# A change to a kernel

A Trainium2 kernel in raw Bass. Each change is traced through the code before it is run; then its result is given, and at the end why.

## The inputs

The reference program's inputs, by name, type and shape:

~~~text
x: float32 [8, 256, 256]
ctx_1024: float32 [8, 256, 256]
L0_xattn_Wq: float32 [256, 256]
L0_xattn_bq: float32 [256]
L0_xattn_Wk: float32 [256, 256]
L0_xattn_bk: float32 [256]
L0_xattn_Wv: float32 [256, 256]
L0_xattn_bv: float32 [256]
L0_xattn_Wo: float32 [256, 256]
L0_xattn_bo: float32 [256]
L0_ffn_router_w1: float32 [256, 128]
L0_ffn_router_w2: float32 [128, 16]
L0_ffn_w1: float32 [16, 256, 512]
L0_ffn_w2: float32 [16, 256, 512]
L0_ffn_w3: float32 [16, 512, 256]
L1_xattn_Wq: float32 [1024, 256]
L1_xattn_bq: float32 [1024]
L1_xattn_Wk: float32 [1024, 256]
L1_xattn_bk: float32 [1024]
L1_xattn_Wv: float32 [1024, 256]
L1_xattn_bv: float32 [1024]
L1_xattn_Wo: float32 [256, 1024]
L1_ffn_router_w: float32 [8, 256]
L1_ffn_w1: float32 [256, 3072]
L1_ffn_w2: float32 [3072, 256]
L2_ffn_ln_gamma: float32 [256]
L2_ffn_ln_beta: float32 [256]
L2_ffn_fc1_q: int32 [256, 1024]
L2_ffn_fc1_scales: float32 [2, 1024]
L2_ffn_fc1_bias: float32 [1024]
L2_ffn_fc2_q: int32 [1024, 256]
L2_ffn_fc2_scales: float32 [8, 256]
L2_ffn_fc2_bias: float32 [256]
L3_xattn_in_proj_weight: float32 [768, 256]
L3_xattn_in_proj_bias: float32 [768]
L3_xattn_out_proj_weight: float32 [256, 256]
L3_xattn_out_proj_bias: float32 [256]
L3_ffn_weight: float32 [256, 256]
L3_ffn_bias: float32 [256]
~~~

## The kernel

This version passes the check below. Parts that the changes do not touch are left out, as marked.

~~~python
from contextlib import ExitStack
import concourse.bass as bass
from concourse import mybir
P = 128
F32 = mybir.dt.float32
F32R = mybir.dt.float32r
I32 = mybir.dt.int32
U32 = mybir.dt.uint32
ALU = mybir.AluOpType
ACT = mybir.ActivationFunctionType
AX = mybir.AxisListType
B, S, D = 8, 256, 256
TILES = B * S // P
KC = D // P
TB = S // P
EPS = 1e-5
BANK = 512
def first(n):
    return isinstance(n, int) and n == 0
def after(engine, sem, n):
    if not (isinstance(n, int) and n <= 0):
        engine.wait_ge(sem, n)
class Chip:
    pass
def norm_stats(nc, dve, src, sem, buf, tile0, n, count, at=0):
    for j in range(n):
        last = nc.vector.bn_stats(buf.stats[:, at + j, :], src[:, tile0 + j, :])
# ... lines 28 to 31 left out
        last = nc.vector.bn_aggr(buf.mv[:, at + j, :], buf.stats[:, at + j, :])
    last.then_inc(sem["aggr"], 1)
    dve.wait_ge(sem["aggr"], count + 1)
    nc.vector.tensor_tensor(buf.veps[:, at:at + n], buf.veps[:, at:at + n], buf.mv[:, at:at + n, 1], ALU.add).then_inc(sem["veps"], 1)
def norm_rstd(nc, pool, chip, sem, buf, n, count, at=0):
    pool.wait_ge(sem["veps"], count + 1)
    nc.gpsimd.tensor_tensor(buf.rstd[:, at:at + n], buf.veps[:, at:at + n], chip.minus_half[:, 0:n], ALU.pow).then_inc(sem["rstd"], 1)
def norm_apply(nc, dve, src, sem, buf, tile0, n, count, out, sem_out, at=0):
    dve.wait_ge(sem["rstd"], count + 1)
    for j in range(n):
        last = nc.vector.tensor_scalar(out[:, j, :], src[:, tile0 + j, :], buf.mv[:, at + j, 0:1], buf.rstd[:, at + j:at + j + 1],
                                       ALU.subtract, ALU.mult)
    last.then_inc(sem_out, 1)
def early_norms(nc):
    at = -(-nc.sbuf_base // 32) * 32
    buf, words = Bufs(), 0
    for name, shape in (("stats", [P, TILES, 6]), ("mv", [P, TILES, 2]), ("veps", [P, TILES]), ("rstd", [P, TILES]), ("hn", [P, TILES, D])):
        size = 1
        for n in shape[1:]:
            size *= n
        alias = nc.alloc_sbuf_tensor_at(f"early_{name}", shape, F32, offset=at + 4 * words)
        if name == "stats":
            buf.stats = alias
        elif name == "mv":
            buf.mv = alias
        elif name == "veps":
            buf.veps = alias
        elif name == "rstd":
            buf.rstd = alias
        else:
            buf.hn = alias
        words += size
    buf.words = words
    return buf
def early_stats(nc, dve, chip, sem, g):
    norm_stats(nc, dve, chip.x, sem, chip.early, g * GT, GT, g, g * GT)
def early_rstd(nc, pool, chip, sem, g):
    norm_rstd(nc, pool, chip, sem, chip.early, GT, g, g * GT)
def early_apply(nc, dve, chip, sem, g):
    norm_apply(nc, dve, chip.x, sem, chip.early, g * GT, GT, g, chip.early.hn[:, g * GT:(g + 1) * GT, :], sem["hn"], g * GT)
def stage_semaphores(nc, chip, stage, names):
    sems = {name: nc.alloc_semaphore(name=f"{stage}_{name}") for name in names.split()}
    chip.sems.this_stage += sems.values()
    return sems
class SemaphoreReuse:
    def __init__(self):
        self.last_stage, self.this_stage = [], []
    def next_stage(self):
        self.last_stage, self.this_stage = self.this_stage, []
    def clear_last_stage(self, nc):
        if self.last_stage:
            nc.clear_and_free_semaphores(self.last_stage)
class Bufs:
    pass
def norm_buffers(nc, ctx, stage, n):
    buf = Bufs()
    buf.stats = ctx.enter_context(nc.sbuf_tensor(f"{stage}_stats", [P, n, 6], F32))
    buf.mv = ctx.enter_context(nc.sbuf_tensor(f"{stage}_mv", [P, n, 2], F32))
    buf.veps = ctx.enter_context(nc.sbuf_tensor(f"{stage}_veps", [P, n], F32))
    buf.rstd = ctx.enter_context(nc.sbuf_tensor(f"{stage}_rstd", [P, n], F32))
    return buf
def wide_front(nc, chip, ctx, stage):
    p = Bufs()
    p.at = (nc.sbuf_usable_end - 3 * 4 * KC * S) // 32 * 32
    p.ctxT, p.ctx_hi, p.ctx_lo = (nc.alloc_sbuf_tensor_at(f"{stage}_{name}", [P, KC, S], dt, offset=p.at + 4 * KC * S * i)
                                  for i, (name, dt) in enumerate((("ctxT", F32), ("ctx_hi", F32R), ("ctx_lo", F32R))))
    p.sem = {name: nc.alloc_semaphore(name=f"{stage}_{name}") for name in "ctx ctx_hi ctx_lo ahead".split()}
    p.rounds = [("k", 0), ("v", 0), ("v", 1), ("k", 1), ("v", 2), ("v", 3)]
    p.banks = [ctx.enter_context(nc.psum_tensor(f"{stage}_bank{i}", [P, BANK], F32)) for i in range(6)]
    return p
def head_attention(nc, chip, stage, w, prefetch, p):
    H, HD = 16, 64
    SCALE = HD ** -0.5
    E = H * HD
    NCH = E // P
    HPC = P // HD
    NU = NCH * TB
    NB = 2
    NPROB = 4
    NPB = 2
    LAG = 3
# ... lines 113 to 119 stand in the diff
    FIRST_STEP = {("q", 1): 0, ("k", 2): 1, ("q", 2): 2, ("k", 3): 3, ("q", 3): 4}
    first_rounds = early + list(FIRST_STEP)
    OUT_STEP = LAG + 2
    CTX_STEP = LAG + 3
    OUT = len(rounds) % NPB
    PER = [len(rounds[k::NPB]) for k in range(NPB)]
    FEWER = [len(rounds[k::NPB]) - len(first_rounds[k::NPB]) for k in range(NPB)]
    def unit(u):
        c, qt = divmod(u, TB)
        return c, (2 * c, 2 * c + 1), qt
    def rows(h):
        return (slice(0, HD), slice(HD, P)) if h % 2 == 0 else (slice(HD, P), slice(0, HD))
    COPIES = {"k": 6, "q": 4}
    def rounds_at(s, b, more, delay=0):
        if first(b):
            own = [name for name in first_rounds if name in FIRST_STEP and FIRST_STEP[name] + delay == s]
        else:
            own = [name for name in rounds if STEP[name] + delay == NU + s]
        return [(name, b) for name in own] + [(name, b + 1) for name in rounds if more and STEP[name] + delay == s]
    with ExitStack() as ctx:
        def sb(name, shape, dt=F32):
            return ctx.enter_context(nc.sbuf_tensor(f"{stage}_{name}", shape, dt))
        def pb(name, shape):
            return ctx.enter_context(nc.psum_tensor(f"{stage}_{name}", shape, F32))
        nb = norm_buffers(nc, ctx, stage, TB)
        hn = sb("hn", [P, TB, D])
        hT_hi, hT_lo = sb("hT_hi", [P, KC, S], F32R), sb("hT_lo", [P, KC, S], F32R)
        ctxT, ctx_hi, ctx_lo = p.ctxT, p.ctx_hi, p.ctx_lo
        fresh = {what: [sb(f"{what}_fresh_{n}", [P, CPR, S], F32R) for n in ("hi", "lo")] for what in "kq"}
        k_hi = sb("k_hi", [P, H, S], F32R)
        k_lo = sb("k_lo", [P, H, S], F32R)
        q2 = sb("q2", [P, H, S], F32R)
        vb = sb("vb", [P, TB, E])
        prob = sb("prob", [P, NPROB, 2, S])
        probT = sb("probT", [P, 2, KC, 2, S])
        oT_hi = sb("oT_hi", [P, NCH, TB, P], F32R)
        oT_lo_late = sb("oT_lo", [P, NCH - w.oT_early, TB, P], F32R)
        nmax = sb("nmax", [P, NPROB, 2])
        rsum = sb("rsum", [P, NPROB, 2])
        rinv = sb("rinv", [P, NPROB, 2])
        ps_score = [p.banks[i][:, :].rearrange("p (i s) -> p i s", i=2) for i in range(NB)]
        ps_T = [p.banks[2 + i][:, :].rearrange("p (k i s) -> p k i s", k=KC, i=2) for i in range(2)]
        ps_o = [p.banks[4 + i][:, 0:S] for i in range(2)]
        ps_p = [pb(f"proj{i}", [P, BANK]) for i in range(NPB)]
        ahead = dict(zip(p.rounds, (p.banks[i] for i in (2, 3, 4, 5, 0, 1))))
        assert nc.sbuf_base <= p.at
        sb("first_context", [P, (nc.sbuf_usable_end - nc.sbuf_base) // 4 - 8])
        sem = stage_semaphores(nc, chip, stage,
                   "stats aggr veps rstd hn zeros proj0 proj1 out hT_hi hT_lo k_hi k_lo "
                   "q_hi q_lo vb score nmax prob rinv probn T probT pv oT oT_lo Wo_hi Wo_lo xadd wload x x_rest "
                   "k_placed0 k_placed1 k_placed2 k_placed3 q_placed0 q_placed1 q_placed2 q_placed3 e_stats e_aggr e_veps e_rstd e_hn")
        chip.sems.this_stage += p.sem.values()
        sem.update(p.sem)
        e_sem = {name: sem["e_" + name] for name in "stats aggr veps rstd hn".split()}
        weights = {"k": (w.WkT, w.Wk_hi, w.Wk_lo), "q": (w.WqT, w.Wq_hi, w.Wq_lo), "v": (w.WvT, w.Wv_hi, w.Wv_lo)}
        proj = (sem["proj0"], sem["proj1"])
        def order(f):
            return first_rounds if first(f) else rounds
        def bank(f, name):
            if first(f) and name in ahead:
                return ahead[name]
            return ps_p[order(f).index(name) % NPB]
        def projected(f, name):
            if first(f) and name in ahead:
                return sem["ahead"], p.rounds.index(name) + 1
            r = order(f).index(name)
            return proj[r % NPB], f * PER[r % NPB] + r // NPB + 1 - (0 if first(f) else FEWER[r % NPB])
        def placed(f, what, i):
            return sem[f"{what}_placed{i}"], 16 * COPIES[what] * (f + 1)
        def consumed(f, name):
            if name == "hT":
                return sem["hT_lo"], f + 1
            what, i = name
            if what == "v":
                return sem["vb"], f * NV + i + 1
            return sem[what + "_lo"], f * NCH + (i + 1) * CPR
        def oT_lo(c):
            return w.oT_lo[c] if c < w.oT_early else oT_lo_late[:, c - w.oT_early, :, :]
        block = ctx.enter_context(nc.Block())
        @block.sync
        def _(sp):
            def context(f):
                if not first(f):
# ... lines 203 to 209 left out
            def place(f, what, i, parts=("hi", "lo")):
                sp.wait_ge(sem[what + "_lo"], f * NCH + (i + 1) * CPR)
# ... lines 212 to 218 left out
            def places(b, more, part=None):
                for s in range(NU):
# ... lines 221 to 223 left out
                    if s == LAG + 2 and part is not None:
# ... lines 225 to 229 left out
            place(0, "k", 1)
            places(0, True)
            n = prefetch.beside(sp, sem["wload"])
            for b in range(1, B - 1):
                places(b, True, b - 1 if b - 1 < prefetch.early_parts else None)
            n += prefetch.early_parts
            places(B - 1, False)
            sp.wait_ge(sem["vb"], B * NV)
            n += prefetch.behind(sp, sem["wload"])
            sp.wait_ge(sem["wload"], 16 * n)
        @block.tensor
        def _(pe):
            def claim(f, name):
                r = order(f).index(name)
                if r >= NPB:
                    pe.wait_ge(*consumed(f, order(f)[r - NPB]))
                elif not first(f):
                    last_of_bank = order(f - 1)[r::NPB][-1]
                    pe.wait_ge(*consumed(f - 1, last_of_bank))
                    if r == OUT:
                        after(pe, sem["xadd"], f - 1)
                return ps_p[r % NPB]
            def front(f, name):
                if name == "hT":
                    pe.wait_ge(sem["hn"], f + 1)
                else:
                    if name == ("k", 0) or first(f) and name == ("k", 2):
                        pe.wait_ge(sem["ctx_lo"], f + 1)
                    if name == ("q", 0):
                        pe.wait_ge(sem["hT_lo"], f + 1)
                    W, W_hi, W_lo = weights[name[0]]
                ps = claim(f, name)
                if name == "hT":
                    for j in range(TB):
                        for kc in range(KC):
                            last = nc.tensor.transpose(ps[:, kc * S + j * P:kc * S + (j + 1) * P],
                                                       hn[:, j, kc * P:(kc + 1) * P], chip.ident[:, :])
                elif name[0] == "v":
                    half, j = divmod(name[1], TB)
                    passes = [(c, wt, kc) for c, wt in ((ctx_hi, W_hi), (ctx_hi, W_lo), (ctx_lo, W_hi)) for kc in range(KC)]
                    for n, (c, wt, kc) in enumerate(passes):
                        last = nc.tensor.matmul(ps[:, :], c[:, kc, j * P:(j + 1) * P], wt[:, kc, half * BANK:(half + 1) * BANK],
                                                start=(n == 0), stop=(n == len(passes) - 1))
                else:
                    hi, lo = (ctx_hi, ctx_lo) if name[0] == "k" else (hT_hi, hT_lo)
                    passes = [(wt, x, kc) for wt, x in ((W_hi, hi), (W_hi, lo), (W_lo, hi)) for kc in range(KC)]
                    for o in range(CPR):
                        c = name[1] * CPR + o
                        for n, (wt, x, kc) in enumerate(passes):
                            last = nc.tensor.matmul(ps[:, o * S:(o + 1) * S], wt[:, kc, c * P:(c + 1) * P], x[:, kc, :],
                                                    start=(n == 0), stop=(n == len(passes) - 1))
                last.then_inc(projected(f, name)[0], 1)
            def scores(b, u):
                c, hh, qt = unit(u)
                if qt == 0 and c % CPR == 0:
                    pe.wait_ge(*placed(b, "k", c // CPR))
                    pe.wait_ge(*placed(b, "q", c // CPR))
                after(pe, sem["prob"], b * NU + u + 1 - NB)
                for i in range(2):
                    q = q2[:, hh[i], qt * P:(qt + 1) * P]
                    nc.tensor.matmul(ps_score[u % NB][:, i, :], q, k_hi[:, hh[i], :], start=True, stop=False)
                    last = nc.tensor.matmul(ps_score[u % NB][:, i, :], q, k_lo[:, hh[i], :], start=False, stop=True)
                last.then_inc(sem["score"], 1)
            def transposes(b, u):
                pe.wait_ge(sem["probn"], b * NU + u + 1)
                after(pe, sem["probT"], b * NU + u - 1)
                for i in range(2):
                    for kc in range(KC):
                        last = nc.tensor.transpose(ps_T[u % 2][:, kc, i, :], prob[:, u % NPROB, i, kc * P:(kc + 1) * P], chip.ident[:, :])
                last.then_inc(sem["T"], 1)
            def weighted_values(b, c):
                if c % (NCH // 2) == 0:
                    pe.wait_ge(sem["vb"], b * NV + (1 if c == 0 else 2) * TB)
                if first(b) and c == 1:
                    pe.wait_ge(*consumed(0, ("k", 1)))
                pe.wait_ge(sem["probT"], b * NU + TB * (c + 1))
                after(pe, sem["oT_lo"], b * NCH + c - 1)
                for kc in range(KC):
                    for i in range(2):
                        at = (2 * c + i) * HD
# ... lines 310 to 329 stand in the diff
                    if s >= LAG:
# ... lines 331 to 338 stand in the diff
                        weighted_values(b - 1, (NU + s - LAG) // TB - 1)
                    for name, f in rounds_at(s, b, more):
                        front(f, name)
            for name in early:
                front(0, name)
            pe.wait_ge(sem["zeros"], 2)
            pe.wait_ge(sem["vb"], NV)
            pe.wait_ge(*consumed(0, ("k", 0)))
            batch(0, True)
            with pe.Fori(1, B - 1) as b:
                batch(b, True)
            batch(B - 1, False)
            for u in range(NU - LAG, NU + 1):
                if u < NU:
                    transposes(B - 1, u)
                if u % TB == 0:
                    weighted_values(B - 1, u // TB - 1)
            output(B - 1)
        @block.vector
        def _(dve):
            def context_low(f):
                dve.wait_ge(sem["ctx_hi"], f + 1)
                nc.vector.tensor_tensor(ctx_lo[:, :, :], ctxT[:, :, :], ctx_hi[:, :, :].bitcast(F32), ALU.subtract).then_inc(sem["ctx_lo"], 1)
            def hT_low(f):
                dve.wait_ge(sem["hT_hi"], f + 1)
                nc.vector.tensor_tensor(hT_lo[:, :, :], bank(f, "hT")[:, :].rearrange("p (k s) -> p k s", k=KC), hT_hi[:, :, :].bitcast(F32),
                                        ALU.subtract).then_inc(sem["hT_lo"], 1)
            def low_part(what, f, c):
                if c % CPR == 0:
                    dve.wait_ge(sem[what + "_hi"], f * NCH + c + CPR)
                ps, o = bank(f, (what, c // CPR)), c % CPR
                (hi, lo), bias = fresh[what], (w.bk if what == "k" else w.bq)
                nc.vector.scalar_tensor_tensor(lo[:, o, :], ps[:, o * S:(o + 1) * S], bias[:, c:c + 1], hi[:, o, :].bitcast(F32),
                                               ALU.add, ALU.subtract).then_inc(sem[what + "_lo"], 1)
            def place_v(f, i):
                dve.wait_ge(*projected(f, ("v", i)))
                half, j = divmod(i, TB)
                at = slice(half * BANK, (half + 1) * BANK)
                nc.vector.tensor_copy(vb[:, j, at], bank(f, ("v", i))[:, :]).then_inc(sem["vb"], 1)
            def read_round(f, name):
                if name == "hT":
                    hT_low(f)
                elif name[0] == "v":
                    place_v(f, name[1])
                else:
                    for c in range(name[1] * CPR, (name[1] + 1) * CPR):
                        low_part(name[0], f, c)
            def largest(b, u):
                dve.wait_ge(sem["score"], b * NU + u + 1)
                nc.vector.tensor_reduce(nmax[:, u % NPROB, :], ps_score[u % NB][:, :, :], AX.X, ALU.max, negate=True).then_inc(sem["nmax"], 1)
            def normalise(b, u):
                dve.wait_ge(sem["prob"], b * NU + u + 1)
                nc.vector.reciprocal(rinv[:, u % NPROB, :], rsum[:, u % NPROB, :]).then_inc(sem["rinv"], 1)
                dve.wait_ge(sem["rinv"], b * NU + u + 1)
                for i in range(2):
                    last = nc.vector.tensor_scalar(prob[:, u % NPROB, i, :], prob[:, u % NPROB, i, :], rinv[:, u % NPROB, i:i + 1], None, ALU.mult)
                last.then_inc(sem["probn"], 1)
            def low_output(b, c):
                dve.wait_ge(sem["oT"], b * NCH + c + 1)
                nc.vector.scalar_tensor_tensor(oT_lo(c), ps_o[c % 2][:, :].rearrange("p (q s) -> p q s", q=TB), w.bv[:, c:c + 1], oT_hi[:, c, :, :].bitcast(F32),
                                               ALU.add, ALU.subtract).then_inc(sem["oT_lo"], 1)
            def add(b):
                dve.wait_ge(sem["out"], b + 1)
                xt = chip.x[:, bass.ds(b * TB, TB), :]
                nc.vector.tensor_tensor(xt, xt, ps_p[OUT][:, :].rearrange("p (j d) -> p j d", j=TB), ALU.add).then_inc(sem["xadd"], 1)
            def batch(b, more):
                for s in range(NU):
                    largest(b, s)
                    for name, f in rounds_at(s, b, more, delay=1):
                        read_round(f, name)
                    if s >= 1:
# ... lines 410 to 416 stand in the diff
                    if more and s == 0:
                        if first(b):
                            for back in chip.x_back[1:]:
                                dve.wait_ge(back, 16)
# ... lines 421 to 427 stand in the diff
                            dve.wait_ge(*placed(B - 1, what, NKQ - 1))
                        early_stats(nc, dve, chip, e_sem, 0)
                    if not more and s == NU - 1:
                        early_apply(nc, dve, chip, e_sem, 0)
                    if more and s == CTX_STEP:
                        context_low(b + 1)
            dve.wait_ge(chip.x_back[0], 16)
            norm_stats(nc, dve, chip.x, sem, nb, 0, TB, 0)
            read_round(0, ("k", 0))
            norm_apply(nc, dve, chip.x, sem, nb, 0, TB, 0, hn, sem["hn"])
            for name in [*early, ("k", 1)]:
                read_round(0, name)
            batch(0, True)
            with dve.Fori(1, B - 1) as b:
                batch(b, True)
            batch(B - 1, False)
            normalise(B - 1, NU - 1)
            for s in range(NU, NU + LAG + 2):
                if (s - 1 - LAG) % TB == 0:
                    low_output(B - 1, (s - 1 - LAG) // TB - 1)
                if s == NU + 1:
                    early_stats(nc, dve, chip, e_sem, 1)
            early_apply(nc, dve, chip, e_sem, 1)
            for g in range(2, chip.early_groups):
                early_stats(nc, dve, chip, e_sem, g)
                early_apply(nc, dve, chip, e_sem, g)
            add(B - 1)
        @block.scalar
        def _(act):
            def context_high(f):
                act.wait_ge(sem["ctx"], 16 * KC * (f + 1))
                if not first(f):
                    act.wait_ge(*projected(f - 1, ("v", NV - 1)))
                nc.scalar.copy(ctx_hi[:, :, :], ctxT[:, :, :]).then_inc(sem["ctx_hi"], 1)
            def hT_high(f):
                act.wait_ge(*projected(f, "hT"))
                nc.scalar.copy(hT_hi[:, :, :], bank(f, "hT")[:, :].rearrange("p (k s) -> p k s", k=KC)).then_inc(sem["hT_hi"], 1)
            def high_part(what, f, c):
                act.wait_ge(*projected(f, (what, c // CPR)))
                ps, o = bank(f, (what, c // CPR)), c % CPR
                if o == 0:
                    if c > 0:
                        act.wait_ge(*placed(f, what, c // CPR - 1))
                    elif not first(f):
                        act.wait_ge(*placed(f - 1, what, NKQ - 1))
                hi, bias = fresh[what][0], (w.bk if what == "k" else w.bq)
                nc.scalar.activation(hi[:, o, :], ps[:, o * S:(o + 1) * S], ACT.Identity, bias=bias[:, c:c + 1]).then_inc(sem[what + "_hi"], 1)
            def read_round(f, name):
                if name == "hT":
                    hT_high(f)
                elif name[0] in "kq":
                    for c in range(name[1] * CPR, (name[1] + 1) * CPR):
                        high_part(name[0], f, c)
            def exponentials(b, u):
                act.wait_ge(sem["nmax"], b * NU + u + 1)
                for i in range(2):
                    last = nc.scalar.activation(prob[:, u % NPROB, i, :], ps_score[u % NB][:, i, :], ACT.Exp,
                                                bias=nmax[:, u % NPROB, i:i + 1], accum_out=rsum[:, u % NPROB, i:i + 1])
                last.then_inc(sem["prob"], 1)
            def keep_probT(b, u):
                c, hh, qt = unit(u)
                act.wait_ge(sem["T"], b * NU + u + 1)
                if qt == 0:
                    after(act, sem["pv"], b * NCH + c - 1)
                nc.scalar.copy(probT[:, c % 2, :, :, qt * P:(qt + 1) * P], ps_T[u % 2][:, :, :, :]).then_inc(sem["probT"], 1)
            def keep_output(b, c):
                act.wait_ge(sem["pv"], b * NCH + c + 1)
                nc.scalar.activation(oT_hi[:, c, :, :], ps_o[c % 2][:, :].rearrange("p (q s) -> p q s", q=TB), ACT.Identity,
                                     bias=w.bv[:, c:c + 1]).then_inc(sem["oT"], 1)
            def batch(b, more):
                for s in range(NU):
                    for name, f in rounds_at(s, b, more, delay=1):
                        read_round(f, name)
                    if s >= LAG:
                        keep_probT(b, s - LAG)
# ... lines 503 to 509 stand in the diff
                    if more and s == CTX_STEP:
                        context_high(b + 1)
            def zeros(h):
                own, other = rows(h)
                finite = chip.ident[other, :].unsqueeze(1).unsqueeze(1).to_broadcast([HD, NCH, KC, P])
                nc.scalar.activation(k_lo[other, :, :].rearrange("p (c h) (a b) -> p c h a b", h=2, b=P)[:, :, h, :, :], finite, ACT.Copy,
                                     scale=0.0).then_inc(sem["zeros"], 1)
            def place_first_queries():
                act.wait_ge(sem["q_hi"], CPR)
                for half in range(2):
                    own, other = rows(half)
                    act.dma_start(q2[own, slice(half, 2 * CPR, 2), :].bitcast(F32),
                                  fresh["q"][0][own, :, :].bitcast(F32)).then_inc(placed(0, "q", 0)[0], 16)
            def keep_first_v(i):
                act.wait_ge(*projected(0, ("v", i)))
                half, j = divmod(i, TB)
                nc.scalar.copy(vb[:, j, half * BANK:(half + 1) * BANK], bank(0, ("v", i))[:, :]).then_inc(sem["vb"], 1)
            read_round(0, ("k", 0))
            zeros(0)
            keep_first_v(0)
            read_round(0, "hT")
            for i in range(1, NV):
                keep_first_v(i)
            read_round(0, ("q", 0))
            place_first_queries()
            zeros(1)
            read_round(0, ("k", 1))
            batch(0, True)
            with act.Fori(1, B - 1) as b:
                batch(b, True)
            batch(B - 1, False)
            for u in range(NU - LAG, NU + 1):
                if u < NU:
                    keep_probT(B - 1, u)
                if u % TB == 0:
                    keep_output(B - 1, u // TB - 1)
        @block.gpsimd
        def _(pool):
            chip.sems.clear_last_stage(nc)
            norm_rstd(nc, pool, chip, sem, nb, TB, 0)
            norm_rstd(nc, pool, chip, sem, nb, TB, 1)
            nc.gpsimd.tensor_copy(w.Wo_hi, w.WoT).then_inc(sem["Wo_hi"], 1)
            pool.wait_ge(sem["Wo_hi"], 1)
            nc.gpsimd.tensor_tensor(w.Wo_lo, w.WoT, w.Wo_hi.bitcast(F32), ALU.subtract).then_inc(sem["Wo_lo"], 1)
            with pool.Fori(2, B) as f:
                norm_rstd(nc, pool, chip, sem, nb, TB, f)
            for g in range(chip.early_groups):
                early_rstd(nc, pool, chip, e_sem, g)
def narrow_head_attention(nc, chip, stage, w, prefetch, late=(), x_rest=(), linear=None, out=None, start=(), ready=None):
    H, HD = 16, 16
    SCALE = HD ** -0.5
    E = H * HD
    NCH = E // P
    NPAIR = H // 2
    NT = B * NPAIR
    PPU = 4
    NUNIT = NT // PPU
    UPB = NPAIR // PPU
    PPG = 2
    NG = NT // PPG
    GPB = NPAIR // PPG
    RING = 4
    NPT = 4
    NO = 4
    NV = 3
    NPROJ = 3
    LAG = 7
    HALF = 64
    K1, K2 = 3 * HD, 3 * HD + 2
    STRIP = 2 * HD
    STATS, APPLY, CTX = -14, -13, -9
    FIRST = STATS
    if ready:
        FIRST = 0
    EVENTS = []
    for f in range(B):
        EVENTS += [(8 * f - 10, 0, "hT", f), (8 * f - 8, 0, "q", f), (8 * f - 6 if f != 0 else -12, 0, "k", f),
                   (8 * f - 2 if f != 0 else -6, 1, "v", f), (8 * f + 20, 3, "out", f)]
    for u in range(NUNIT):
        EVENTS += [(4 * u + 4, 2, "mT", u), (4 * u + LAG + 6, 2, "OT", u), (4 * u + LAG + 8, 2, "BT", u)]
# ... lines 590 to 616 left out
    def group_at(s):
        n, odd = divmod(s - LAG - PPG, PPG)
        return n if not odd and 0 <= n < NG else None
    with ExitStack() as ctx:
# ... lines 621 to 628 left out
        else:
# ... lines 630 to 635 left out
            k_hi, k_lo, q_hi, q_lo = (sb(n, [P, NCH, S], F32R) for n in ("k_hi", "k_lo", "q_hi", "q_lo"))
# ... lines 637 to 643 left out
        oT = sb("oT", [P, NCH, TB, P])
# ... lines 645 to 655 left out
        names = ("stats aggr veps rstd hn ones bq W_hi W_lo ctx ctx_hi ctx_lo xbias wload late x_next x_rest "
                 "row_of_ones ka_ones x_first ident k_raw q_raw v_raw consts hTp qp kp vp mTp OTp BTp outp hT_hi hT_lo q_hi q_lo k_hi k_lo vb m_hi m_lo rinv on oT xadd "
# ... lines 658 to 662 left out
        sem = {**stage_semaphores(nc, chip, stage, " ".join(name for name in names.split() if name not in made)), **made}
# ... lines 664 to 666 left out
        consumed = {"hT": "hT_lo", "q": "q_lo", "k": "k_lo", "v": "vb", "mT": "m_lo", "OT": "on", "BT": "oT", "out": "xadd", "XT": "kept", "lin": "l_xadd"}
# ... lines 668 to 720 left out
        def _(pe):
            def project(kind, n):
                if BEFORE[kind, n] is not None:
                    was, m = BEFORE[kind, n]
                    pe.wait_ge(sem[consumed[was]], m + 1)
# ... lines 726 to 734 left out
                elif kind in "qkv":
# ... lines 736 to 750 left out
                elif kind == "mT":
                    pe.wait_ge(sem["nmax"], 2 * PPU * (n + 1))
                    for qt in range(TB):
                        last = nc.tensor.transpose(ps[0:2 * PPU, qt * P:(qt + 1) * P], nmax[:, n % 2, qt, :], chip.ident[:, :])
                elif kind == "OT":
                    pe.wait_ge(sem["osb"], 2 * (n + 1))
                    for qt in range(TB):
                        for g in range(2):
                            at = (qt * 2 + g) * P
                            last = nc.tensor.transpose(ps[:, at:at + P], osb[:, (2 * n + g) % NO, qt * P:(qt + 1) * P], chip.ident[:, :])
                elif kind == "BT":
                    pe.wait_ge(sem["on"], n + 1)
                    for qt in range(TB):
                        last = nc.tensor.transpose(ps[:, qt * P:(qt + 1) * P], on[:, n % 2, qt, :], chip.ident[:, :])
                elif kind == "XT":
# ... lines 766 to 769 left out
                elif kind == "lin":
# ... lines 771 to 774 left out
                else:
                    if n == 0 and late:
                        pe.wait_ge(sem["late"], 16 * len(late))
                    pe.wait_ge(sem["oT"], NCH * (n + 1))
                    for qt in range(TB):
                        for c in range(NCH):
                            last = nc.tensor.matmul(ps[:, qt * D:(qt + 1) * D], oT[:, c, qt, :], w.WoT[:, c, :], start=(c == 0), stop=(c == NCH - 1))
# ... lines 782 to 824 left out
            for T in range(FIRST, LAST):
                t = T - LAG
# ... lines 827 to 833 left out
        def _(dve):
# ... lines 835 to 844 left out
                nc.vector.tensor_tensor(hT_lo[:, :, :], bank("hT", f)[:, :].rearrange("p (k s) -> p k s", k=KC),
                                        hT_hi[:, :, :].bitcast(F32), ALU.subtract).then_inc(sem["hT_lo"], 1)
            def low_part(kind, f):
# ... lines 848 to 852 left out
                for c in range(NCH):
# ... lines 854 to 875 left out
            def add(b):
# ... lines 877 to 880 left out
                nc.vector.tensor_tensor(xt, xt, bank("out", b)[:, :].rearrange("p (j d) -> p j d", j=TB), ALU.add).then_inc(sem["xadd"], 1)
            def read_round(kind, n):
                if kind == "hT":
                    hT_low(n)
                elif kind in "qk":
                    low_part(kind, n)
                elif kind == "mT":
                    maxima_low(n)
                elif kind == "OT":
                    normalise(n)
                elif kind == "out":
                    add(n)
                elif kind == "lin":
# ... lines 894 to 899 left out
            def quantise(i, k):
                src = (linear.W if i == 0 else l_hn[:, :, :]).rearrange("p j (n k) -> p j n k", k=BLOCK)
                blocks = lambda ap: ap.rearrange("p (j n) -> p j n", j=TB)
                if k == 0 and i > 0:
                    dve.wait_ge(sem["xadd"], i)
                    norm_stats(nc, dve, chip.x, l_sem, lb, (i - 1) * TB, TB, i - 1)
                elif k == 2 and i == B:
                    dve.wait_ge(sem["v"], i)
                    norm_apply(nc, dve, chip.x, l_sem, lb, (i - 1) * TB, TB, i - 1, l_hn, sem["l_hn"])
                elif k == 3:
# ... lines 910 to 917 left out
                elif k == 4:
# ... lines 919 to 923 left out
                elif k == 5:
# ... lines 925 to 929 left out
                elif k == 6:
# ... lines 931 to 934 left out
                elif k == 7:
# ... lines 936 to 939 left out
                elif k == 8 and i == B:
# ... lines 941 to 986 left out
        def _(act):
# ... lines 988 to 1002 left out
                nc.scalar.copy(hT_hi[:, :, :], bank("hT", f)[:, :].rearrange("p (k s) -> p k s", k=KC)).then_inc(sem["hT_hi"], 1)
            def high_part(kind, f):
# ... lines 1005 to 1009 left out
                for c in range(NCH):
# ... lines 1011 to 1042 left out
            def keep_output(n):
                act.wait_ge(sem["pv"], n + 1)
                after(act, sem["OTp"], (n - NO) // 2 + 1)
                nc.scalar.copy(osb[:, n % NO, :], ps_o[:, :]).then_inc(sem["osb"], 1)
# ... lines 1047 to 1050 left out
            def read_round(kind, n):
                if kind == "hT":
                    hT_high(n)
                elif kind in "qk":
                    high_part(kind, n)
                elif kind == "v":
                    keep_v(n)
                elif kind == "mT":
                    maxima_high(n)
                elif kind == "BT":
                    keep_oT(n)
                elif kind == "XT":
# ... lines 1063 to 1074 left out
            for T in range(FIRST, LAST + 1):
                t = T - LAG
# ... lines 1077 to 1099 left out
                if group_at(T - 1) is not None:
                    keep_output(group_at(T - 1))
# ... lines 1102 to 1172 left out
def expert_choice_ffn(nc, chip, stage, w, prefetch, heads, p):
# ... lines 1174 to 1181 left out
    with ExitStack() as ctx:
# ... lines 1183 to 1189 left out
        hT = sb("hT", [P, KC, B * S])
# ... lines 1191 to 1216 left out
        sem = stage_semaphores(nc, chip, stage,
                   "stats aggr veps rstd hn hTp hT hidden routerT logit top next nmax exp slotp slot "
                   "saved x_saved heads_hi heads_lo rows_due gathered0 gathered1 rowsTp rowsT up gate y y_hi y_lo rowsT_lo W_hi W_lo down weighted added wload raw")
# ... lines 1220 to 1250 left out
        def _(pe):
# ... lines 1252 to 1255 left out
                    after(pe, sem["hT"], (g - 1) * KC + kc + 1)
# ... lines 1257 to 1260 left out
                pe.wait_ge(sem["hT"], (g + 1) * KC)
# ... lines 1262 to 1354 left out
            for name, ps in zip(p.rounds, ahead):
# ... lines 1356 to 1470 left out
                    nc.scalar.copy(hT[:, kc, g * GN:(g + 1) * GN], ps_T[kc][:, :]).then_inc(sem["hT"], 1)
# ... lines 1472 to 1579 left out
def context_attention(nc, chip, stage, prefetch, w, q):
    with ExitStack() as ctx:
# ... lines 1582 to 1587 left out
        hT = sb("hT", [P, KC, S])
# ... lines 1589 to 1599 left out
        sem = stage_semaphores(nc, chip, stage, "stats aggr veps rstd hn hTp hT score nmax prob T probT rinv out xadd ctxT ctxr wload raw shared paired taken")
# ... lines 1601 to 1603 left out
        def _(sp):
# ... lines 1605 to 1613 left out
            for f in range(B):
                context(f)
                if f == B - 4:
                    raw = prefetch.first(sp, sem["raw"])
# ... lines 1618 to 1623 left out
        def _(pe):
            def transpose_h(f):
                pe.wait_ge(sem["hn"], f + 1)
                after(pe, sem["hT"], f)
# ... lines 1628 to 1631 left out
            def scores(f):
                pe.wait_ge(sem["ctxT"], 16 * KC * (f + 1))
                pe.wait_ge(sem["hT"], f + 1)
                after(pe, sem["prob"], f - 1)
                for qt in range(TB):
                    for kc in range(KC):
                        last = nc.tensor.matmul(ps_s[f % 2][:, qt, :], hT[:, kc, qt * P:(qt + 1) * P], ctxT[:, kc, bass.ds(f * S, S)],
                                                start=(kc == 0), stop=(kc == KC - 1))
                last.then_inc(sem["score"], 1)
            def transpose_prob(b):
                pe.wait_ge(sem["prob"], b + 1)
                after(pe, sem["probT"], b)
                for qt in range(TB):
                    for kc in range(KC):
                        last = nc.tensor.transpose(ps_T[:, kc, qt, :], prob[:, qt, kc * P:(kc + 1) * P], chip.ident[:, :])
                last.then_inc(sem["T"], 1)
            def values(b):
                pe.wait_ge(sem["ctxr"], 16 * (b + 1))
                pe.wait_ge(sem["probT"], b + 1)
                after(pe, sem["xadd"], b)
                for qt in range(TB):
                    for kc in range(KC):
                        last = nc.tensor.matmul(ps_o[:, qt, :], probT[:, kc, qt, :], ctxr[:, b * TB + kc, :], start=(kc == 0), stop=(kc == KC - 1))
# ... lines 1655 to 1668 left out
        def _(dve):
# ... lines 1670 to 1693 left out
            def invert(b):
                dve.wait_ge(sem["prob"], b + 1)
                after(dve, sem["xadd"], b)
                nc.vector.reciprocal(rinv[:, :], rsum[:, :]).then_inc(sem["rinv"], 1)
            def add(b):
# ... lines 1699 to 1703 left out
                last.then_inc(sem["xadd"], 1)
# ... lines 1705 to 1738 left out
        def _(act):
# ... lines 1740 to 1748 left out
                nc.scalar.mul(hT[:, :, :], ps_h[:, :, :], float(D) ** -0.5).then_inc(sem["hT"], 1)
            def keep_prob(b):
# ... lines 1751 to 1753 left out
                for qt in range(TB):
                    last = nc.scalar.activation(prob[:, qt, :], ps_s[b % 2][:, qt, :], ACT.Exp, bias=nmax[:, qt:qt + 1],
                                                accum_out=rsum[:, qt:qt + 1])
# ... lines 1757 to 1797 left out
def quantised_front(nc, chip, ctx, stage, w):
# ... lines 1799 to 1812 left out
    q.hT = sb("hT", [P, KC, GN])
# ... lines 1814 to 1818 left out
    q.sem = semaphores(stage, "stats aggr veps rstd hn hTp hT hT_hi hT_lo dequant W_hi W_lo half_b2 up y y_hi y_lo down hb xres xadd wload")
    sa, sem = q.sa, q.sem
# ... lines 1821 to 1823 left out
            after(pe, sem["hT"], g * KC + kc + 1 - KC)
# ... lines 1825 to 1853 left out
                                 scale=w.gamma[:, kc:kc + 1]).then_inc(sem["hT"], 1)
        for kc in range(KC):
            act.wait_ge(sem["hT"], g * KC + kc + 1)
# ... lines 1857 to 1860 left out
def narrow_front(nc, chip, stage, w, even, even_parts, odd_parts):
    p = Bufs()
    E, NCH, RING, PPU, HD, HALF = D, D // P, 4, 4, 16, 64
# ... lines 1864 to 1882 left out
    sem = {name: nc.alloc_semaphore(name=f"{stage}_{name}")
           for name in ("stats aggr veps rstd hn hTp hT_hi hT_lo bq W_hi W_lo ctx ctx_hi ctx_lo row_of_ones ka_ones "
                        "kp k_hi k_lo qp q_hi q_lo qrow0 qrow1 qrow2 qrow3 krow0 krow1 krow2 krow3").split()}
    p.sem = sem
# ... lines 1887 to 1952 left out
    def high_part(act, kind, ps):
# ... lines 1954 to 1957 left out
        for c in range(NCH):
            last = nc.scalar.activation(hi[:, c, :], ps[:, c * S:(c + 1) * S], ACT.Identity, bias=bias[:, c:c + 1])
        last.then_inc(sem[kind + "_hi"], 1)
    def low_part(dve, kind, ps):
# ... lines 1962 to 1965 left out
        for c in range(NCH):
# ... lines 1967 to 1980 left out
def quantised_ffn(nc, chip, stage, w, prefetch, q, p):
# ... lines 1982 to 1984 left out
    with ExitStack() as ctx:
# ... lines 1986 to 1989 left out
        na, h, hT_hi, hT_lo, sa, sem = q.na, q.h, q.hT_hi, q.hT_lo, q.sa, q.sem
# ... lines 1991 to 2016 left out
        def _(pe):
# ... lines 2018 to 2026 left out
            def down(g):
                for t in range(GT):
                    if t % 2 == 0:
                        after(pe, sem["xadd"], g * 2 + t // 2 - 1)
# ... lines 2031 to 2056 left out
        def _(dve):
# ... lines 2058 to 2060 left out
            def add(g):
                dve.wait_ge(sem["xres"], g + 1)
                for i in range(2):
                    dve.wait_ge(sem["down"], g * 2 + i + 1)
                    xt = chip.x[:, bass.ds(g * GT + 2 * i, 2), :]
                    nc.vector.scalar_tensor_tensor(xt, ps_z[i][:, :, :], 0.5, xt, ALU.mult, ALU.add).then_inc(sem["xadd"], 1)
            nc.vector.tensor_scalar(half_b2[:, :], w.b2, 0.5, None, ALU.mult).then_inc(sem["half_b2"], 1)
            def group(g):
# ... lines 2069 to 2071 left out
                elif g == 2:
                    steps = {1: lambda: p.low_part(dve, "q", ps_p[0]), 3: lambda: batch_stats(2), 5: lambda: p.apply(dve, 2), 6: lambda: batch_stats(3)}
                elif g == 3:
# ... lines 2075 to 2096 left out
            def batch_stats(f):
                dve.wait_ge(sem["xadd"], f + 1)
# ... lines 2099 to 2151 left out
def top2_experts(nc, chip, stage, w, prefetch):
    WIDTHS = [256] * 4 + [512] * 4
# ... lines 2154 to 2156 left out
    NCH = sum(WIDTHS) // P
# ... lines 2158 to 2165 left out
    with ExitStack() as ctx:
# ... lines 2167 to 2173 left out
        hT = chip.spare_words.rearrange("p (q k s) -> p q k s", q=2, k=KC)
        W2_hi = sb("W2_hi", [P, NCH * D], F32R)
# ... lines 2176 to 2219 left out
        sem = stage_semaphores(nc, chip, stage,
                   "consts late cleared stats aggr veps rstd hn saved hTp hT routed score top both rank W_hi W_lo col pair rows table "
                   "gathered0 gathered1 gathered2 gathered3 gathered4 gathered5 hT_last scoreT scorep rowsTp rowsT rowsT_lo up relu sq yTp y_hi y_lo down z")
# ... lines 2223 to 2258 left out
                    after(pe, sem["hT"], (g - 1) * KC + kc + 1)
# ... lines 2260 to 2264 left out
                    pe.wait_ge(sem["hT"], (g + 1) * KC)
                else:
                    pe.wait_ge(sem["hT"], g * KC + 1)
# ... lines 2268 to 2478 left out
                    nc.scalar.copy(hT[:, g % 2, kc, :], ps_T[kc][:, :]).then_inc(sem["hT"], 1)
# ... lines 2480 to 2554 left out
def load_heads(a, prefix, E, at, parts, high=None):
# ... lines 2556 to 2571 left out
    if not narrow:
        w.Wq_hi, w.Wk_hi, w.Wv_hi = three(high)
        chunks = lambda words: words.rearrange("p (c d) -> p c d", c=n)
        w.Wo_lo, w.Wo_hi = chunks(parts[:, 3 * KC * E:3 * KC * E + n * D]), chunks(high[:, 5 * KC * E:5 * KC * E + n * D])
        bare = parts[:, 3 * KC * E + n * D:]
        w.oT_lo = [bare[:, i:i + D].rearrange("p (q s) -> p q s", q=TB) for i in (*range(0, E, D), E + 32)]
        w.oT_early = len(w.oT_lo)
# ... lines 2579 to 2582 left out
    def fetch(sp, sem, late=True):
# ... lines 2584 to 2590 left out
def load_quantised(a, at, parts):
# ... lines 2592 to 2604 left out
    prefetch.first = lambda sp, sem: fetch(sp, sem, [(w.q1, a["L2_q1"].rearrange("(k p) f -> p k f", p=P)), (w.s1, a["L2_s1"].partition_broadcast(P)),
# ... lines 2606 to 2798 left out
~~~

## The check

Each version is built for the chip and then run in the instruction-level simulator with its race detector on. The run must end, and the outputs must be finite and agree with the reference within bounds. A version can fail by a data race, a semaphore race, a deadlock, NaN or inf, wrong values, a read of memory that it has not written, or a refusal by the build. The simulator fills memory that was never written with NaN and refuses most reads of bytes that still belong to an earlier tile.

## Change 1, to the kernel above

~~~diff
--- before.py
+++ after.py
@@ -113,7 +113,7 @@
     CPR = BANK // S
     NKQ = NCH // CPR
     NV = TB * E // BANK
-    STEP = {"hT": 6, ("k", 0): 7, ("q", 0): 8, ("k", 1): 10, ("q", 1): 11, ("v", 0): 12, ("k", 2): 13, ("v", 1): 14, ("q", 2): 15,
+    STEP = {"hT": 7, ("k", 0): 8, ("q", 0): 9, ("k", 1): 10, ("q", 1): 11, ("v", 0): 12, ("k", 2): 13, ("v", 1): 14, ("q", 2): 15,
             ("k", 3): NU + 1, ("q", 3): NU + 2, ("v", 2): NU + LAG, ("v", 3): NU + LAG + 1}
     rounds = list(STEP)
     early = ["hT", ("q", 0)]
@@ -310,20 +310,22 @@
                         last = nc.tensor.matmul(ps_o[c % 2][i * HD:(i + 1) * HD, :], vb[:, kc, at:at + HD], probT[:, c % 2, kc, i, :],
                                                 start=(kc == 0), stop=(kc == KC - 1))
                 last.then_inc(sem["pv"], 1)
-            def output(b):
-                pe.wait_ge(sem["oT_lo"], (b + 1) * NCH)
-                if first(b):
-                    pe.wait_ge(sem["Wo_lo"], 1)
-                held = rounds[OUT::NPB][-1]
-                pe.wait_ge(*consumed(b + 1 if not isinstance(b, int) or b < B - 1 else b, held))
-                after(pe, sem["xadd"], b)
-                for qt in range(TB):
+            def output(b, qts=range(TB)):
+                if qts[0] == 0:
+                    pe.wait_ge(sem["oT_lo"], (b + 1) * NCH)
+                    if first(b):
+                        pe.wait_ge(sem["Wo_lo"], 1)
+                    held = rounds[OUT::NPB][-1]
+                    pe.wait_ge(*consumed(b + 1 if not isinstance(b, int) or b < B - 1 else b, held))
+                    after(pe, sem["xadd"], b)
+                for qt in qts:
                     for c in range(NCH):
                         passes = (oT_hi[:, c, qt, :], w.Wo_hi), (oT_hi[:, c, qt, :], w.Wo_lo), (oT_lo(c)[:, qt, :], w.Wo_hi)
                         for n, (o, wt) in enumerate(passes):
                             last = nc.tensor.matmul(ps_p[OUT][:, qt * D:(qt + 1) * D], o, wt[:, c, :],
                                                     start=(c == 0 and n == 0), stop=(c == NCH - 1 and n == len(passes) - 1))
-                last.then_inc(sem["out"], 1)
+                if qts[-1] == TB - 1:
+                    last.then_inc(sem["out"], 1)
             def batch(b, more):
                 for s in range(NU):
                     scores(b, s)
@@ -331,8 +333,8 @@
                         transposes(b, s - LAG)
                     elif not first(b):
                         transposes(b - 1, NU + s - LAG)
-                    if s == OUT_STEP and not first(b):
-                        output(b - 1)
+                    if OUT_STEP <= s < OUT_STEP + TB and not first(b):
+                        output(b - 1, range(s - OUT_STEP, s - OUT_STEP + 1))
                     if s > LAG and (s - LAG) % TB == 0:
                         weighted_values(b, (s - LAG) // TB - 1)
                     elif s <= LAG and (NU + s - LAG) % TB == 0 and not first(b):
@@ -410,7 +412,9 @@
                         normalise(b, s - 1)
                     elif not first(b):
                         normalise(b - 1, NU - 1)
-                    if s > LAG + 1 and (s - 1 - LAG) % TB == 0:
+                    if s == OUT_STEP + TB:
+                        low_output(b, 0)
+                    elif s > LAG + TB + 1 and (s - 1 - LAG) % TB == 0:
                         low_output(b, (s - 1 - LAG) // TB - 1)
                     elif s <= LAG + 1 and (NU + s - 1 - LAG) % TB == 0 and not first(b):
                         low_output(b - 1, (NU + s - 1 - LAG) // TB - 1)
@@ -421,7 +425,7 @@
                         norm_stats(nc, dve, chip.x, sem, nb, (b + 1) * TB, TB, b + 1)
                     if more and s == 2:
                         norm_apply(nc, dve, chip.x, sem, nb, (b + 1) * TB, TB, b + 1, hn, sem["hn"])
-                    if s == OUT_STEP + 1 and not first(b):
+                    if s == OUT_STEP + TB and not first(b):
                         add(b - 1)
                     if not more and s == NU - 3:
                         for what in "kq":
@@ -503,7 +507,11 @@
                     elif not first(b):
                         keep_probT(b - 1, NU + s - LAG)
                     exponentials(b, s)
-                    if s > LAG and (s - LAG) % TB == 0:
+                    if s == OUT_STEP + 1:
+                        if not first(b):
+                            act.wait_ge(sem["out"], b)
+                        keep_output(b, 0)
+                    elif s > LAG + TB and (s - LAG) % TB == 0:
                         keep_output(b, (s - LAG) // TB - 1)
                     elif s <= LAG and (NU + s - LAG) % TB == 0 and not first(b):
                         keep_output(b - 1, (NU + s - LAG) // TB - 1)
~~~

### Trace

1. Hunks in order.
 - `STEP`: hT 6→7, ("k",0) 7→8, ("q",0) 8→9. This touches `hn`, `hT_hi/lo`, and projection banks `ps_p[0]` and `ps_p[1]`.
 - PE `output(b, qts)`: the waits move under `qts[0] == 0`, and the `out` increment under `qts[-1] == TB - 1`. It touches `ps_p[OUT]`, `oT_hi`, `oT_lo`.
 - PE `batch`: output runs over steps 5 and 6, one qt each.
 - DVE: `low_output(b, 0)` moves from step 6 to step 7.
 - DVE: `add(b-1)` moves from step 6 to step 7.
 - ACT: `keep_output(b, 0)` moves from step 5 to step 6, with a new wait on `out` >= b.

2. Constants. NCH=8, TB=2, NU=16, LAG=3, OUT_STEP=5, CTX_STEP=6, CPR=2, NV=4, NPB=2. `rounds` keeps its order of 13 names, so OUT=13%2=1 and PER=[7,6]. Bank 0 holds hT,q0,q1,k2,q2,q3,v3; bank 1 holds k0,k1,v0,v1,k3,v2. `first_rounds` has 7 names, so FEWER=[3,3]. The order is unchanged, so every semaphore count in `projected` and `consumed` is unchanged.

3. Is the new schedule free of two rounds in one step or a reversed pair? Steps 7,8,9,10,11,12,13,14,15 hold one round each, then 17–20 wrap to steps 1–4 of the next batch. q0 at PE step 9 needs `hT_lo` f+1. hT is issued at PE step 7, `hT_high` runs first in ACT step 8, and `hT_low` runs in DVE step 8 after `largest(b, 8)`, which needs only scores(8), issued at the head of PE step 8. Nothing there waits for PE step 9, so the wait can be met.

4. k0 at PE step 8 waits `ctx_lo` >= f+1, v2 of f-1 consumed, and `xadd` >= f-1. With f=b+1 the last is `xadd` >= b, which `add(b-1)` supplies in DVE step 7. DVE step 7 needs score(7) (PE step 7), `prob` for unit 6 (ACT step 6), `oT` from `keep_output(b,0)` (ACT step 6) and `out` >= b (PE step 6). All are issued before PE step 8's front call, so there is no cycle. This is also why k0 had to follow the moved add, and it does.

5. Does any round write bank 1 between the two halves of output? PE steps 5 and 6 hold no round: v3 is step 4 and hT step 7, both bank 0. v2, the last bank-1 user, is at step 3, and the qt 0 half waits `consumed(b, v2)`, that is `vb` >= 4b+3, from DVE step 4. The qt 1 half follows on the same queue, needing no repeat of those waits.

6. Does splitting disturb accumulation? qt 0 writes columns 0–255 and finishes all 24 passes, then qt 1 starts on columns 256–511 of the same bank. The Trainium skill (PSUM) says a first matmul clears the written bits of the whole bank, not data; qt 0 no longer accumulates by then. `weighted_values(b,0)` intervenes at step 5, but it writes `ps_o[0]`, bank 4 of `p.banks`. Values stand.

7. `out` counting. The step 5 call has qts=[0], no increment; the step 6 call has qts=[1], one increment. Batch 1 gives out=1 and batch 7 gives out=7. The tail `output(B - 1)` uses range(2): it takes waits and increment both, giving 8. `add(b-1)` waits `out` >= b and `add(7)` waits 8. The counts agree.

8. `oT_hi` overwrite. Formerly `weighted_values(b,0)` followed all of output(b-1) on PE, so `pv` implied the reads were over. Now at PE step 5 the qt 0 half precedes it and the qt 1 half, reading `oT_hi[:, c, 1, :]`, comes at step 6. Can `keep_output(b,0)` write `oT_hi[:, 0]` early? ACT step 6 first executes `act.wait_ge(sem["out"], b)`, and that increment is on the last matmul of qt 1. PE matmuls complete in program order by the Trainium skill (TensorE), so all reads are over. Later chunks follow on the same ACT queue after that wait.

9. `oT_lo(0)` overwrite by `low_output(b,0)`: it waits `oT` >= 8b+1, the increment of `keep_output(b,0)`, itself behind the `out` wait. The order carries through, for both early and late storage.

10. Are all chunks still kept once, in order? ACT: s=1→chunk 6 and s=3→chunk 7 of b-1; s=5 matches no branch; s=6→0; s=7→1, 9→2, … 15→5. DVE: s=0→5, 2→6, 4→7 of b-1; s=6 matches none (6 > 6 is false); s=7→0; s=8→1, … 14→4. Tail: ACT u=14→6 and u=16→7; DVE s=16→5, 18→6, 20→7. Eight each, in order.

11. Can the new ACT wait hang? In batch b=1, ACT step 6 reaches it after `exponentials(1,6)`. PE needs `oT_lo` >= 8 at step 5: chunk 7 of batch 0 is kept in ACT step 3 and lowered in DVE step 4. PE step 6 needs `prob` for unit 4 (ACT step 4) and `probn` for unit 3 (DVE step 4). `weighted_values(1,0)` needs `probT` of unit 1 (ACT step 4) and `oT_lo` >= 7. None is behind ACT's wait. DVE step 6's `context_low` waits on ACT step 6's `context_high`, after the wait; PE steps 5 and 6 need no later DVE work than the unit 6 maximum, whose consumer is ACT, and that is at the head of DVE step 6.

12. PE waits on delayed chunks: `weighted_values(b,1)` at step 7 needs `oT_lo` >= 8b; c=2 at step 9 needs 8b+1, from DVE step 7. It rewrites `ps_o[0]` only after `low_output(b,0)`, and c=1 uses the other bank.

13. First batch: no output, `not first(b)` skips the `out` wait, and chunk 0 is kept at step 6. hT of f=1 at step 7 claims bank 0 after q3 of f=0 (step 4); k0 claims bank 1 after k3 (step 3). Last batch: with `more` False only own rounds at steps 1–4 run, and `add(6)` at step 7 precedes `early_stats` at step 13.

14. The `hn` write at DVE step 2 remains before hT at step 7, held by `hn` >= f+1. The previous hT transposes are behind `hT_low` of the prior batch on DVE. The bodies of `context`, `place` and `places` are partly left out; the visible waits are on counts that did not change, and rounds keep their sequence.

15. The riskiest new access is the ACT write of `oT_hi[:, 0]` beside output's second half; `act.wait_ge(sem["out"], b)` closes it. No fault was found, so the forecast is a pass, with the unprinted SP lines the residual doubt.

Verdict before the run: it passes the check (chance of passing: 92 in 100).

### Result

The version passed the check. It also gave the right result on a Trainium2 chip.

## Why change 1 passed

A near version failed with a data race:

~~~text
RaceCondition: Single-core race (core 0)
WRITE(a2_oT_hi) without proper synchronization with prior op READ(a2_oT_hi) which is PE instruction #3444, but this WRITE is only synchronized with PE instructions through #3434.
Prior Instruction I-7035 :  PE Matmult out=[dt.float32@a2_proj1_set+256:[[512, 128], [1, 256]]] in=[dt.float32r@area_even_parts_49_set+6144:[[9728, 128], [1, 256]], dt.float32r@a2_oT_hi_set+128:[[2048, 128], [1, 128]]] start_tensor_calc=False stop_tensor_calc=False tile_size=(128, 128) tile_position=(0, 0) 
[cut]
~~~

From that version to this one:

~~~diff
--- before.py
+++ after.py
@@ -114,5 +114,5 @@
     NKQ = NCH // CPR
     NV = TB * E // BANK
-    STEP = {"hT": 6, ("k", 0): 8, ("q", 0): 9, ("k", 1): 10, ("q", 1): 11, ("v", 0): 12, ("k", 2): 13, ("v", 1): 14, ("q", 2): 15,
+    STEP = {"hT": 7, ("k", 0): 8, ("q", 0): 9, ("k", 1): 10, ("q", 1): 11, ("v", 0): 12, ("k", 2): 13, ("v", 1): 14, ("q", 2): 15,
             ("k", 3): NU + 1, ("q", 3): NU + 2, ("v", 2): NU + LAG, ("v", 3): NU + LAG + 1}
     rounds = list(STEP)
@@ -335,5 +335,5 @@
                         transposes(b - 1, NU + s - LAG)
                     if OUT_STEP <= s < OUT_STEP + TB and not first(b):
-                        output(b - 1, (s - OUT_STEP,))
+                        output(b - 1, range(s - OUT_STEP, s - OUT_STEP + 1))
                     if s > LAG and (s - LAG) % TB == 0:
                         weighted_values(b, (s - LAG) // TB - 1)
@@ -413,5 +413,7 @@
                     elif not first(b):
                         normalise(b - 1, NU - 1)
-                    if s > LAG + 1 and (s - 1 - LAG) % TB == 0:
+                    if s == OUT_STEP + TB:
+                        low_output(b, 0)
+                    elif s > LAG + TB + 1 and (s - 1 - LAG) % TB == 0:
                         low_output(b, (s - 1 - LAG) // TB - 1)
                     elif s <= LAG + 1 and (NU + s - 1 - LAG) % TB == 0 and not first(b):
@@ -506,5 +508,9 @@
                         keep_probT(b - 1, NU + s - LAG)
                     exponentials(b, s)
-                    if s > LAG and (s - LAG) % TB == 0:
+                    if s == OUT_STEP + 1:
+                        if not first(b):
+                            act.wait_ge(sem["out"], b)
+                        keep_output(b, 0)
+                    elif s > LAG + TB and (s - LAG) % TB == 0:
                         keep_output(b, (s - LAG) // TB - 1)
                     elif s <= LAG and (NU + s - LAG) % TB == 0 and not first(b):
~~~

The riskiest place is the overwrite of chunk 0 of `oT_hi`. `output(b - 1)` now runs `qt` 0 at step 5 and `qt` 1 at step 6, while `weighted_values(b, 0)` still runs at step 5, between the halves. `keep_output(b, 0)` otherwise waits only for `pv` >= 8b+1, which that step 5 work supplies, so `pv` no longer implies that the second half has read `oT_hi`. Before the split it did, because all of `output` preceded `weighted_values(b, 0)` on PE.

`act.wait_ge(sem["out"], b)` restores the order. `out` is raised only under `qts[-1] == TB - 1`, by the last matmul of `qt` 1, and the Trainium skill (TensorE) says matmuls complete in program order.

The near version kept `keep_output(b, 0)` at step 5 without that wait. Its message names a read of `a2_oT_hi_set+128`, which is chunk 0, `qt` 1 (128 words per block), with output at `a2_proj1_set+256`, the second half. The write was synchronized only through #3434, before #3444. The message does not print the writing instruction; it is likely `keep_output(b, 0)`.

`low_output(b, 0)` inherits the order through `oT` >= 8b+1. The ordering rule comes from the code and the message.

The trace in hindsight. The forecast was right, and for the right cause: step 8 decided it, and step 9 carries the order to `oT_lo`.

Step 4 is false in "why k0 had to follow the moved add". With `("k", 0)` at step 7, PE would wait for `xadd` after issuing `scores(b, 7)`. DVE step 7 then needs that score, `out` from PE step 6 and ACT step 6 work, so PE stalls without a cycle. That arrangement was not run.

The other counts recompute: 24 passes, `out` reaching 8, eight chunks kept once. Step 14 leaned on partly left-out SP lines; the pass settles that doubt for the check, and the chip run gave the right result.

To carry over. When a PE block is split across steps and another PE block lands between the parts, check every overwrite that was ordered by the later block's semaphore, and find a wait that covers the last part, such as one on its increment or on that of a later PE matmul.
